# A change to a kernel

A Trainium2 kernel in raw Bass. Each change is traced through the code before it is run; then its result is given, and at the end why.

## The inputs

From the reference program:

~~~python
kernel_name = 'mk_vit_tower_cls_d1_tok_img768_r4_ffe6b0'
~~~

The reference program's inputs, by name, type and shape:

~~~text
x: float32 [8, 3, 128, 128]
cls_tok: float32 [1, 1, 192]
L0_tok_W: float32 [768, 192]
L0_tok_b: float32 [192]
L0_tok_positions: float32 [1, 192, 14, 14]
L0_tok_cls_embedding: float32 [1, 1, 192]
L0_attn_Wqr: float32 [192, 192]
L0_attn_Wqi: float32 [192, 192]
L0_attn_Wkr: float32 [192, 192]
L0_attn_Wki: float32 [192, 192]
L0_attn_Wv: float32 [192, 192]
L0_ffn_attn_q: float32 [4, 192, 768]
L0_ffn_attn_k: float32 [4, 192, 768]
L0_ffn_attn_v: float32 [4, 192, 768]
L0_ffn_attn_o: float32 [4, 768, 192]
L0_ffn_ffn_wi: float32 [4, 192, 768]
L0_ffn_ffn_wo: float32 [4, 768, 192]
L0_ffn_ln1: float32 [4, 192]
L0_ffn_ln2: float32 [4, 192]
L0_ffn_ln_f: float32 [192]
L0_ffn_rel_emb: float32 [32, 12]
L0_ffn_gate_w: float32 [2, 192, 8]
L0_ffn_moe_w1: float32 [2, 8, 192, 768]
L0_ffn_moe_w2: float32 [2, 8, 768, 192]
~~~

## The kernel

This version passes the check below. Parts that the changes do not touch are left out, as marked.

~~~python
from contextlib import ExitStack
import numpy as _np
import concourse.bass as bass
from concourse import mybir
ALU = mybir.AluOpType
ACT = mybir.ActivationFunctionType
AX_X = mybir.AxisListType.X
F32 = mybir.dt.float32
F32R = mybir.dt.float32r
U32 = mybir.dt.uint32
I32 = mybir.dt.int32
B, S = 8, 66
PATCHES = 64
D, TAIL = 192, 64
HALF_B = B // 2
NT = HALF_B * S
H, DK = 12, 64
HC, DC = 12, 16
F = 768
KT = F // 128
LAYERS, EXPERTS = 4, 8
MOE_LAYERS = (1, 3)
PATCH_K = 768 // 128
HG = H // 2
RT, RTN = 3, NT // 3
# ... lines 26 to 32 left out
def stages():
# ... lines 34 to 40 left out
    def split_block(layer, blk):
        yield ("split", None, "w1", layer, blk)
        yield ("split", None, "w2", layer, blk)
    yield ("bias", 0)
    for name in ("emb", "mean"):
        for hf in range(2):
            yield (name, hf, "tokens") if name == "mean" else (name, hf)
    yield ("squares", 0, "complex")
    yield ("norm", 0, "complex", 0)
    yield ("squares", 1, "complex")
# ... lines 51 to 92 stand in the diff
        last = blocks_of(layer) - 1
        if layer not in MOE_LAYERS:
            yield ("qk", 0, layer)
            if layer == 0:
                yield ("mean", 1, "encoder")
                yield ("squares", 1, "encoder")
                beside = [[("norm", "encoder", 0)], [("scale", "encoder", 0), ("squares", "ln1")], [("norm", "ln1", 0)], [("scale", "ln1", 0)]]
# ... lines 100 to 216 left out
class Tally:
    def __init__(self):
        self.n = 0
    def next(self):
        self.n += 1
        return self.n
def vit_tower(nc, patches, tok_w, pos, vecs, wcomplex, wvc, sign, onehot, rel_emb,
              attn_q, attn_k, attn_v, attn_o, ffn_wi, ffn_wo, gate_w, moe_w1, moe_w2, out):
    with ExitStack() as ctx:
        def sb(name, shape, dt=F32):
            return ctx.enter_context(nc.sbuf_tensor(name, shape, dt))
        def sem(name):
            return ctx.enter_context(nc.semaphore(name))
        hT = sb("hT", [128, 2, B * S])
# ... lines 231 to 237 stand in the diff
        xs = [sb(f"xs{i}", [128, 3, NT], F32R) for i in range(2)]
        qk = sb("qk", [128, 2, KT, NT])
# ... lines 240 to 246 stand in the diff
        rs = sb("rs", [RTN, 2, RT])
        newton = sb("newton", [RTN, RT])
        half_bits = sb("half_bits", [RTN, RT], I32)
        rt = sb("rt", [128, NT])
        ident = sb("ident", [128, 128])
        mean_w = sb("mean_w", [128, 128])
        vec = sb("vec", [128, 2, NVEC])
# ... lines 254 to 261 stand in the diff
        topi = sb("topi", [RTN, RT, 8], U32)
        topf = sb("topf", [RTN, RT, 8])
# ... lines 264 to 276 stand in the diff
        wvc_sb, oneh_sb, rel_sb, posT = [cwb[:, B * D + i:B * D + j] for i, j in zip(spare, spare[1:])]
# ... lines 278 to 291 stand in the diff
        pd = banks("pd", 3)
        ps = banks("ps", 2)
        in_tok, in_bias, in_small, in_cx = sem("in_tok"), sem("in_bias"), sem("in_small"), sem("in_cx")
        raw_loaded = [sem("raw_loaded0"), sem("raw_loaded1")]
        cx_hi, cx_split = sem("cx_hi"), sem("cx_split")
        chunk_hi = sem("chunk_hi")
        chunk_split = sem("chunk_split")
        pool_step, dve_step = sem("pool_step"), sem("dve_step")
        consts_ready = sem("consts_ready")
        a_full, a_free = sem("a_full"), sem("a_free")
        d_full, d_free = sem("d_full"), sem("d_free")
        s_full, s_free = sem("s_full"), sem("s_free")
        sq_ready, rs_ready, x_ready = sem("sq_ready"), sem("rs_ready"), sem("x_ready")
        csq_free = sem("csq_free")
        sqrt_ready = sem("sqrt_ready")
        max_ready, sub_ready, exp_ready = sem("max_ready"), sem("sub_ready"), sem("exp_ready")
        rcp_ready, prob_ready = sem("rcp_ready"), sem("prob_ready")
# ... lines 309 to 317 left out
        def chunk_source(kind, layer, i):
            if kind == "qkv":
                return (attn_q, attn_k, attn_v)[i][layer]
            if kind == "o":
                return attn_o[layer]
            if i == 0:
                return (ffn_wi if kind == "w1" else ffn_wo)[layer]
            return (moe_w1 if kind == "w1" else moe_w2)[MOE_LAYERS.index(layer), i - 1]
        def rows_in(kind):
# ... lines 327 to 334 stand in the diff
        def x_ready_after(stage):
            return sum(x[0] == "scale" and x[2] in ("complex", "ln1", "ln2") for x in order[:order.index(stage) + 1])
        def hid_split_after(y_stage):
            hid = ("hid",) + y_stage[1:]
            return 2 * sum(x[0] == "hid" for x in order[:order.index(hid) + 1])
        def probs(u):
            return prob_late[:, u - HALF_B] if HALF_B <= u < B else prob[:, u % HALF_B]
# ... lines 342 to 351 left out
        def _(sp):
            sp.dma_start(oneh_sb, onehot).then_inc(in_bias, 16)
            sp.dma_start(rel_sb, rel_emb).then_inc(in_bias, 16)
            sp.dma_start(tokw_sb[:, :, 0:D], tok_w.rearrange("(k p) n -> p k n", p=128)).then_inc(in_tok, 16)
            sp.dma_start(tokw_sb[:, :, D:256], tok_w.rearrange("(k p) n -> p k n", p=128)[:, :, 128:D]).then_inc(in_tok, 16)
            sp.dma_start(patch_sb, patches.rearrange("(k p) n -> p k n", p=128)).then_inc(in_tok, 16)
            sp.dma_start(rawcx[:, 0, :], wcomplex[0:128]).then_inc(in_cx, 16)
            sp.dma_start(rawcx[0:TAIL, 1, :], wcomplex[128:D]).then_inc(in_cx, 16)
            sp.dma_start(rawcx[TAIL:128, 1, :], wcomplex[128:D]).then_inc(in_cx, 16)
            sp.wait_ge(cx_split, 1)
            for c, (kind, layer, i) in enumerate(chunks):
                if c >= 2:
                    sp.wait_ge(chunk_split, c - 1)
                src = chunk_source(kind, layer, i)
                slot = raw[:, c % 2, :]
                if rows_in(kind):
                    dst = slot.rearrange("p (a n) -> p a n", a=2)
                    sp.dma_start(dst[:, 0, :], src[0:128]).then_inc(raw_loaded[c % 2], 16)
                    sp.dma_start(dst[0:TAIL, 1, :], src[128:D]).then_inc(raw_loaded[c % 2], 16)
                    sp.dma_start(dst[TAIL:128, 1, :], src[128:D]).then_inc(raw_loaded[c % 2], 16)
                else:
                    sp.dma_start(slot[:, 0:KT * D].rearrange("p (k n) -> p k n", k=KT),
                                 src.rearrange("(k p) n -> p k n", p=128)).then_inc(raw_loaded[c % 2], 16)
            for hf in range(2):
                sp.wait_ge(out_ready, hf + 1)
                cols = slice(hf * NT, (hf + 1) * NT)
                sp.dma_start(out[0:128, cols], hT[:, 0, cols]).then_inc(out_done, 16)
                sp.dma_start(out[128:D, cols], hT[0:TAIL, 1, cols]).then_inc(out_done, 16)
            sp.wait_ge(out_done, 64)
        @block.gpsimd
        def _(pool):
            steps, chunk_no, subs, muls = Tally(), Tally(), Tally(), Tally()
# ... lines 384 to 386 left out
            def done(ins):
                ins.then_inc(pool_step, 1)
                pool.wait_ge(pool_step, steps.next())
# ... lines 390 to 395 left out
            diagonal(fold, -TAIL).then_inc(consts_ready, 1)
            for e in range(EXPERTS):
                ins = nc.gpsimd.memset(iota[:, e:e + 1], float(e))
            ins.then_inc(consts_ready, 1)
            def low_parts():
                c = chunk_no.next() - 1
                kind, layer, i = chunks[c]
                pool.wait_ge(chunk_hi, c + 1)
                src, hi, lo = chunk_places(c)
                if not rows_in(kind):
                    done(nc.gpsimd.tensor_tensor(lo[:, :, TAIL:], src[:, :, 0:128], hi[:, :, 0:128].bitcast(F32), ALU.subtract))
                    src, hi, lo = src[:, :, 128:], hi[:, :, 128:], lo[:, :, 0:TAIL]
# ... lines 408 to 421 stand in the diff
                name = stage[0]
                if name == "split":
                    low_parts()
                elif name == "croot":
# ... lines 426 to 433 stand in the diff
                        scale_probs()
                elif name == "scores_end":
                    scale_probs()
        @block.tensor
        def _(pe):
            a_no, d_no, s_no, sq_no, rs_no, cacc_no = (Tally() for _ in range(6))
            def next_bank(banks, tally, free):
                g, n = tally.next() - 1, len(banks)
                if g >= n:
                    pe.wait_ge(free, g - n + 1)
                return banks[g % n]
            def bank_a():
                return next_bank(pa, a_no, a_free)
            def bank_d():
                return next_bank(pd, d_no, d_free)
            def bank_s():
                return next_bank(ps, s_no, s_free)
            def mm(out_ap, lhsT, rhs, first, last):
                return nc.tensor.matmul(out_ap, lhsT, rhs, start=first, stop=last)
            def product(out_ap, pairs, full):
                for n, (lhsT, rhs) in enumerate(pairs):
                    last = mm(out_ap, lhsT, rhs, n == 0, n == len(pairs) - 1)
                last.then_inc(full, 1)
# ... lines 457 to 459 left out
            def column_sums(src, full):
                product(bank_d()[:, 0:NT], [(mean_w[:, :], src[:, 0, :]), (mean_w[0:TAIL, :], src[0:TAIL, 1, :])], full)
            def out_pairs(w, x, part):
                pairs = []
                for k in range(KT):
                    if part == "tail":
                        pairs += [(w[:, k, 128:256], x[:, 0, k]), (w[:, k, 128:256], x[:, 1, k])]
                    else:
                        pairs += [(w[:, k, 0:128], x[:, 0, k]), (w[:, k, 0:128], x[:, 1, k]), (w[:, k, 256:384], x[:, 0, k])]
# ... lines 469 to 490 stand in the diff
            def context(u):
# ... lines 492 to 508 stand in the diff
                        if k in (0, 42):
                            bank = bank_s()
                        at = (k % 42) * H
                        last = mm(bank[0:S, at:at + H], oneh_sb[:, S - 1 - k:2 * S - 1 - k], rel_sb, True, True)
                        if k in (41, S - 1):
                            last.then_inc(s_full, 1)
                elif name == "emb":
                    if hf == 0:
                        pe.wait_ge(in_tok, 48)
                        pe.wait_ge(in_small, 16 * SMALL_LOADS)
                        pe.wait_ge(consts_ready, 2)
                    for a in range(2):
                        cols = slice(hf * HALF_B * PATCHES, (hf + 1) * HALF_B * PATCHES)
# ... lines 522 to 528 stand in the diff
                    bank = bank_d()
                    for r in range(RT):
                        cols = slice(r * RTN, (r + 1) * RTN)
                        mm(bank[0:RTN, r:r + 1], sq[:, 0, cols], mean_w[:, 0:1], True, False)
                        last = mm(bank[0:RTN, r:r + 1], sq[0:TAIL, 1, cols], mean_w[0:TAIL, 0:1], False, True)
                    last.then_inc(d_full, 1)
                elif name == "scale":
                    pe.wait_ge(rs_ready, rs_no.next())
                    bank = bank_d()
                    for r in range(RT):
                        last = mm(bank[:, r * RTN:(r + 1) * RTN], rs[:, hf, r:r + 1].to_broadcast([RTN, 128]),
# ... lines 540 to 550 stand in the diff
                                                     (xn[hf][0:TAIL, 1, cols], wvc_sb[0:TAIL, 1, :])], d_full)
# ... lines 552 to 572 stand in the diff
                    pe.wait_ge(x_ready, x_ready_after(("scale", hf, "ln1", layer)))
                    flush()
                    for i in range(2):
                        pe.wait_ge(chunk_split, chunks_until("qkv", layer, i))
                        for m in range(KT):
                            product(bank_a()[:, 0:NT],
                                    split_pairs(wqkv[:, 0, i], wqkv[:, 1, i], xs[hf], slice(m * 128, (m + 1) * 128)), a_full)
                elif name == "v":
                    b = stage[3]
                    pe.wait_ge(chunk_split, chunks_until("qkv", stage[2], 2))
                    for n in range(2):
                        cols = slice(n * F // 2, (n + 1) * F // 2)
# ... lines 585 to 588 left out
                elif name == "scores":
                    b = stage[3]
                    if b == 0:
                        pe.wait_ge(a_free, groups_after(A_GROUPS, ("qk", hf, stage[2])))
                    cols = slice(b * S, (b + 1) * S)
                    for g in range(2):
                        bank = bank_s()
                        row = slice(DK * g, DK * g + DK)
                        for j in range(HG):
                            last = mm(bank[0:S, j * S:(j + 1) * S], qk[row, 0, j, cols], qk[row, 1, j, cols], True, True)
                        last.then_inc(s_full, 1)
                elif name == "pv":
                    layer, b = stage[2:4]
                    if b == 0:
                        pe.wait_ge(a_free, groups_after(A_GROUPS, ("v", hf, layer, HALF_B - 1)))
# ... lines 604 to 617 left out
                elif name == "logits":
                    g = gate[:, MOE_LAYERS.index(stage[2])]
                    pe.wait_ge(x_ready, x_ready_after(("scale", hf, "ln2", stage[2])))
                    bank = bank_d()
                    for r in range(RT):
                        cols = slice(r * RTN, (r + 1) * RTN)
                        at = slice(r * EXPERTS, (r + 1) * EXPERTS)
                        mm(bank[0:RTN, at], xn[hf][:, 0, cols], g[:, 0, :], True, False)
                        last = mm(bank[0:RTN, at], xn[hf][0:TAIL, 1, cols], g[0:TAIL, 1, :], False, True)
                    last.then_inc(d_full, 1)
                elif name == "cwb":
                    pe.wait_ge(cw_ready, 2 * MOE_LAYERS.index(stage[2]) + hf + 1)
                    for e in range(EXPERTS):
                        bank = bank_a()
                        for r in range(RT):
                            last = mm(bank[:, r * RTN:(r + 1) * RTN], cw[:, hf, r, e:e + 1].to_broadcast([RTN, 128]),
                                      ident[0:RTN, 0:RTN], True, True)
                        last.then_inc(a_full, 1)
                        flush()
                elif name == "hid":
                    layer, blk = stage[2:4]
                    if blk == 0:
                        pe.wait_ge(x_ready, x_ready_after(("scale", hf, "ln2", layer)))
                    pe.wait_ge(chunk_split, chunks_until("w1", layer, blk))
# ... lines 642 to 645 left out
                            flush()
                elif name in ("y_tail", "y_main"):
                    layer, blk = stage[2:4]
                    if name == "y_tail":
                        pe.wait_ge(chunk_split, chunks_until("w2", layer, blk))
                        pe.wait_ge(hid_split, hid_split_after(stage))
# ... lines 652 to 658 stand in the diff
                act.wait_ge(a_full, g + 1)
                return pa[g % len(pa)]
            def copy_a(dst, sign=None):
                src = bank_a()[:, 0:NT]
                if sign is None:
                    nc.scalar.activation(dst, src, ACT.Copy).then_inc(a_free, 1)
                else:
                    nc.scalar.activation(dst, src, ACT.Identity, scale=sign).then_inc(a_free, 1)
            def copy_transposed(g):
                src = bank_a()[0:S, 0:HG * S].rearrange("p (h n) -> p h n", h=HG)
                nc.scalar.activation(probT[:, g], src, ACT.Copy).then_inc(a_free, 1)
            def exps():
                u = subs.next() - 1
                act.wait_ge(sub_ready, u + 1)
                nc.scalar.activation(probs(u), probs(u), ACT.Exp).then_inc(exp_ready, 1)
            def high_part():
                c = chunk_no.next() - 1
                kind, layer, i = chunks[c]
                loads[c % 2] += 48 if rows_in(kind) else 16
                act.wait_ge(raw_loaded[c % 2], loads[c % 2])
                if kind == "qkv" and layer:
                    act.wait_ge(a_full, groups_after(A_GROUPS, ("v", 1, layer - 1, HALF_B - 1)))
# ... lines 681 to 687 stand in the diff
                    act.wait_ge(d_full, groups_after(D_GROUPS, ("y_main", 1) + FFN[ffn_no(layer, i) - 2]))
                src, hi, lo = chunk_places(c)
                nc.scalar.activation(hi, src, ACT.Copy).then_inc(chunk_hi, 1)
            for dst, src in ((vec, vecs), (posT, pos), (wvc_sb, wvc)):
                act.dma_start(dst[:, 0, :], src[0:128]).then_inc(in_small, 16)
                act.dma_start(dst[0:TAIL, 1, :], src[128:D]).then_inc(in_small, 16)
                act.dma_start(dst[TAIL:128, 1, :], src[128:D]).then_inc(in_small, 16)
            act.dma_start(sgn[:, :], sign).then_inc(in_small, 16)
            for m in range(len(MOE_LAYERS)):
                act.dma_start(gate[:, m, 0, :], gate_w[m, 0:128]).then_inc(in_small, 16)
                act.dma_start(gate[0:TAIL, m, 1, :], gate_w[m, 128:D]).then_inc(in_small, 16)
            act.wait_ge(in_cx, 48)
            nc.scalar.activation(wcx[0], rawcx, ACT.Copy).then_inc(cx_hi, 1)
# ... lines 701 to 726 stand in the diff
                    layer, b = stage[2:4]
                    if b == 0 and layer - 1 in MOE_LAYERS:
                        act.wait_ge(d_free, groups_after(D_GROUPS, ("y_main", hf, layer - 1, EXPERTS)))
# ... lines 730 to 736 stand in the diff
                    for m in range(2 * KT):
                        copy_a(qk[:, m // KT, m % KT, :])
                elif name == "split":
                    high_part()
                elif name == "hid":
                    blk = stage[3]
                    for m in range(KT):
# ... lines 744 to 747 left out
                        nc.scalar.activation(hid32[:, n % 2, m % 3, :], bank_a()[:, 0:NT],
                                             ACT.Gelu if blk else ACT.Relu).then_inc(a_free, 1)
                elif name == "logits":
                    act.wait_ge(diff_ready, diff_no.next())
# ... lines 752 to 756 left out
        def _(dve):
            d_no, s_no, steps, maxes, sums = (Tally() for _ in range(5))
            hid_no, eg_no, cacc_no = (Tally() for _ in range(3))
            def done(ins):
                ins.then_inc(dve_step, 1)
                dve.wait_ge(dve_step, steps.next())
            def bank_d():
                g = d_no.next() - 1
                dve.wait_ge(d_full, g + 1)
                return pd[g % len(pd)]
            def bank_s():
                g = s_no.next() - 1
                dve.wait_ge(s_full, g + 1)
                return ps[g % 2]
# ... lines 771 to 782 stand in the diff
                nc.vector.tensor_tensor(z[:, 1, :], x[:, 0, :], z[:, 0, :].bitcast(F32), ALU.subtract)
                nc.vector.tensor_tensor(z[TAIL:128, 2, :], x[TAIL:128, 1, :], z[TAIL:128, 2, :].bitcast(F32),
                                        ALU.subtract).then_inc(x_ready, 1)
            def squares(hf, kind):
                src = xn[hf][:, :, :] if kind in ("complex", "encoder") else half(hT, hf)
                nc.vector.tensor_tensor(sq[:, :, :], src, src, ALU.mult).then_inc(sq_ready, 1)
            def norm(hf, kind):
                centered = kind in ("complex", "encoder")
                nc.vector.tensor_scalar(var[:, :], bank_d()[0:RTN, 0:RT], EPS_LN if centered else EPS_RMS, None,
                                        ALU.add).then_inc(d_free, 1)
                dve.wait_ge(d_free, d_no.n)
# ... lines 794 to 796 left out
                for step in range(3):
                    done(nc.vector.tensor_tensor(newton[:, :], y, y, ALU.mult))
                    done(nc.vector.scalar_tensor_tensor(out=newton[:, :], in0=newton[:, :], scalar=-0.5, in1=var[:, :], op0=ALU.mult, op1=ALU.mult))
                    ins = nc.vector.scalar_tensor_tensor(out=y, in0=newton[:, :], scalar=1.5, in1=y, op0=ALU.add, op1=ALU.mult)
# ... lines 801 to 803 left out
            def scale(hf, kind, layer):
                h = half(hT, hf)
                bank = bank_d()
                if kind in ("complex", "encoder"):
                    r2 = bank[:, 0:NT].unsqueeze(1).to_broadcast([128, 2, NT])
                    dst = xn[hf][:, :, :] if kind == "complex" else h
                    nc.vector.tensor_tensor(dst, xn[hf][:, :, :], r2, ALU.mult).then_inc(d_free, 1)
                    dve.wait_ge(d_free, d_no.n)
# ... lines 812 to 815 left out
                for a in range(2):
                    ins = nc.vector.scalar_tensor_tensor(out=xn[hf][:, a, :], in0=h[:, a, :], scalar=vec[:, a, w_no:w_no + 1],
# ... lines 818 to 845 left out
            def add_part(bank, dst, weight, first, last=False):
                if weight is None:
                    if first:
                        ins = nc.vector.tensor_copy(dst, bank[:, 0:NT])
                    else:
                        ins = nc.vector.tensor_tensor(dst, bank[:, 0:NT], dst, ALU.add)
# ... lines 852 to 856 left out
                ins = nc.vector.tensor_tensor(dst, dst, rt[:, :], ALU.add)
                if last:
                    ins.then_inc(cacc_ready, 1)
                    dve.wait_ge(cacc_ready, cacc_no.next())
                else:
                    done(ins)
            for stage in order:
                name, hf = stage[0:2]
                if name == "bias":
                    for k0, k1 in ((0, 42), (42, S)):
                        bank = bank_s()
                        nc.vector.tensor_copy(bias[:, :, k0:k1], bank[0:S, 0:(k1 - k0) * H].rearrange("p (k h) -> p h k", h=H)).then_inc(s_free, 1)
                elif name == "emb":
                    if hf == 0:
                        dve.wait_ge(in_small, 16 * SMALL_LOADS)
                        dve.wait_ge(consts_ready, 2)
                    h = half(hT, hf)
                    for a in range(2):
# ... lines 875 to 877 left out
                        nc.vector.scalar_tensor_tensor(out=hb[:, :, 2:S], in0=bank[:, 0:HALF_B * PATCHES].rearrange("p (b s) -> p b s", b=HALF_B),
                                                       scalar=vec[:, a, 2:3], in1=posT[:, a, :].unsqueeze(1).to_broadcast([128, HALF_B, PATCHES]),
                                                       op0=ALU.add, op1=ALU.add).then_inc(d_free, 1)
                elif name == "mean":
                    h = half(hT, hf)
                    dve.wait_ge(d_free, d_no.n)
# ... lines 884 to 886 left out
                    for a in range(2):
                        ins = nc.vector.scalar_tensor_tensor(out=xn[hf][:, a, :], in0=bank[:, 0:NT], scalar=-1.0, in1=h[:, a, :],
                                                             op0=ALU.mult, op1=ALU.add)
                    ins.then_inc(d_free, 1)
                    dve.wait_ge(d_free, d_no.n)
                elif name == "squares":
                    squares(hf, stage[2])
                elif name == "norm":
# ... lines 895 to 933 stand in the diff
                                                bias[:, heads, :], ALU.add).then_inc(s_free, 1)
                    dve.wait_ge(s_free, s_no.n)
                    max_of(u)
                    if b:
                        sum_of()
                elif name == "scores_end":
                    sum_of()
                elif name == "pv":
                    w = wide[hf][:, :, :, stage[3] * S:(stage[3] + 1) * S]
                    src = bank_d()[:, 0:KT * S].rearrange("p (k n) -> p k n", k=KT)
                    done(nc.vector.tensor_copy(w[:, 0], src))
                    nc.vector.tensor_tensor(w[:, 1], src, w[:, 0].bitcast(F32), ALU.subtract).then_inc(d_free, 1)
# ... lines 946 to 951 left out
                elif name == "hid":
                    for r in range(2):
                        n = hid_no.next() - 1
                        dve.wait_ge(a_free, groups_after(A_GROUPS, stage) - 3 * (1 - r))
# ... lines 956 to 958 left out
                elif name in ("y_tail", "y_main"):
                    layer, blk = stage[2:4]
                    weight = cwb_of(hf, blk - 1) if blk else None
                    if blk == 1 and name == "y_tail":
                        dve.wait_ge(a_free, groups_after(A_GROUPS, ("cwb", hf, layer)))
# ... lines 964 to 972 left out
def kernel(**inputs):
# ... lines 974 to 1002 left out
    for name in _INS:
        a = _np.ascontiguousarray(arrays[name])
        feed[f"in_{name}_dram"] = a
        args.append(nc.dram_tensor(f"in_{name}_dram", a.shape, mybir.dt.from_np(a.dtype), kind="ExternalInput").ap())
    args.append(nc.dram_tensor("out_dram", (D, B * S), mybir.dt.float32, kind="ExternalOutput").ap())
# ... lines 1008 to 1010 left out
~~~

## The check

Each version is built for the chip and then run in the instruction-level simulator with its race detector on. The run must end, and the outputs must be finite and agree with the reference within bounds. A version can fail by a data race, a semaphore race, a deadlock, NaN or inf, wrong values, a read of memory that it has not written, or a refusal by the build. The simulator fills memory that was never written with NaN and refuses most reads of bytes that still belong to an earlier tile.

## Change 1, to the kernel above

~~~diff
--- before.py
+++ after.py
@@ -51,42 +51,51 @@
     yield ("norm", 1, "complex", 0)
     yield ("scale", 0, "complex", 0)
     yield ("scale", 1, "complex", 0)
-    yield ("cproj", 0)
+    for part in range(3):
+        yield ("cproj", 0, part)
+    yield ("split", None, "qkv", 0, 0)
     for b in range(HALF_B):
         yield ("cscores", 0, b)
-    yield ("split", None, "qkv", 0, 0)
-    yield ("split", None, "qkv", 0, 1)
-    yield ("cproj", 1)
+        if b < 3:
+            yield ("cproj", 1, b)
+        if b == 1:
+            yield ("split", None, "qkv", 0, 1)
     yield ("croot", 0)
+    yield ("cvals", 0)
+    yield ("cvals", 1)
+    yield ("split", None, "qkv", 0, 2)
     for b in range(HALF_B):
         yield ("cscores", 1, b)
-    yield ("cexp", 0)
-    yield ("split", None, "qkv", 0, 2)
+    yield ("croot", 1)
+    for b in range(HALF_B):
+        yield ("cexp", 0, b)
+    yield ("ctp", 0, 0)
+    yield ("cexp", 1, 0)
+    yield ("ctp", 0, 1)
     yield ("cpv", 0, 0)
+    yield ("cexp", 1, 1)
+    yield ("ctp", 0, 2)
     yield ("cpv", 0, 1)
-    yield ("ctr", 0, 0)
-    yield ("croot", 1)
+    yield ("cexp", 1, 2)
+    yield ("ctp", 0, 3)
     yield ("cpv", 0, 2)
-    yield ("ctr", 0, 1)
+    yield ("cexp", 1, 3)
     yield ("cpv", 0, 3)
-    yield ("ctr", 0, 2)
-    yield ("cexp", 1)
-    yield ("ctr", 0, 3)
-    yield ("cpv", 1, 0)
     yield ("mean", 0, "encoder")
     yield ("squares", 0, "encoder")
-    yield ("cpv", 1, 1)
+    yield ("ctp", 1, 0)
     yield ("norm", 0, "encoder", 0)
-    yield ("ctr", 1, 0)
-    yield ("cpv", 1, 2)
+    yield ("ctp", 1, 1)
+    yield ("cpv", 1, 0)
     yield ("scale", 0, "encoder", 0)
     yield ("squares", 0, "ln1")
-    yield ("ctr", 1, 1)
+    yield ("ctp", 1, 2)
     yield ("norm", 0, "ln1", 0)
+    yield ("cpv", 1, 1)
+    yield ("ctp", 1, 3)
+    yield ("scale", 0, "ln1", 0)
+    yield ("cpv", 1, 2)
     yield ("cpv", 1, 3)
-    yield ("ctr", 1, 2)
-    yield ("scale", 0, "ln1", 0)
-    yield ("ctr", 1, 3)
     yield ("split", None, "o", 0, 0)
     yield from split_block(0, 0)
     for layer in range(LAYERS):
@@ -231,7 +240,7 @@
         h1T = sb("h1T", [128, 2, B * S])
         wqkv = sb("wqkv", [128, 2, 3, 2, F], F32R)
         wo = sb("wo", [128, KT, 2 * D], F32R)
-        w1 = [sb(f"w1_{i}", [128, 2, 2, F], F32R) for i in range(2)]
+        w1_1 = sb("w1_1", [128, 2, 2, F], F32R)
         w2 = [sb(f"w2_{i}", [128, KT, 2 * D], F32R) for i in range(2)]
         raw = sb("raw", [128, 2, 2 * F])
         xn = [sb(f"xn{i}", [128, 2, NT]) for i in range(2)]
@@ -240,7 +249,6 @@
         vtok = sb("vtok", [128, B, F])
         prob = sb("prob", [S, HALF_B, H, S])
         probT = sb("probT", [S, 2, HG, S])
-        wide = [sb(f"wide{i}", [128, 2, KT, NT], F32R) for i in range(2)]
         bias = sb("bias", [S, H, S])
         sq = sb("sq", [128, 2, NT])
         var = sb("var", [RTN, RT])
@@ -254,8 +262,8 @@
         sgn = sb("sgn", [128, 1])
         cacc = sb("cacc", [128, 2, NT])
         fold = sb("fold", [128, 128])
-        mx = sb("mx", [S, HALF_B, H])
-        rc = sb("rc", [S, HALF_B, H])
+        mx = sb("mx", [S, B, H])
+        rc = sb("rc", [S, B, H])
         gate = sb("gate", [128, len(MOE_LAYERS), 2, EXPERTS])
         lg = sb("lg", [RTN, RT, EXPERTS])
         top = sb("top", [RTN, RT, 8])
@@ -264,13 +272,19 @@
         gsc = sb("gsc", [RTN, RT, 4])
         cw = sb("cw", [RTN, 2, RT, EXPERTS])
         iota = sb("iota", [RTN, EXPERTS])
+        with nc.sbuf_tensor("cq_late", [128, 3, 3, NT], F32) as cq_late, \
+                nc.sbuf_tensor("vc", [S, B, HC // 2, 3, DC], F32) as vc, \
+                nc.sbuf_tensor("csq", [S, 2, 2, 3, 2 * S], F32) as csq, \
+                nc.sbuf_tensor("probT_late", [S, 2, HG, S], F32) as probT_late:
+            pass
+        w1 = [sb("w1_0", [128, 2, 2, F], F32R), w1_1]
+        wide = [sb(f"wide{i}", [128, 2, KT, NT], F32R) for i in range(2)]
         hid32 = qk[:, :, :, :].rearrange("p a k n -> p (a k) n")[:, 0:6, :].rearrange("p (r m) n -> p r m n", r=2)
         cwb = vtok[:, :, :].rearrange("p b n -> p (b n)")
         CWB_AT = HALF_B * F
         def cwb_of(hf, e):
             at = hf * CWB_AT + e * NT
             return cwb[:, at:at + NT]
-        vc = cwb[0:S, 0:B * D].rearrange("p (b n) -> p b n", b=B)
         patch_sb = cwb[:, HALF_B * F:B * F].rearrange("p (k n) -> p k n", k=PATCH_K)
         tokw_sb = cwb[:, 0:2 * F].rearrange("p (k n) -> p k n", k=PATCH_K)
         spare = [0, 2 * D, 2 * D + 2 * S, 2 * D + 2 * S + H, 2 * D + 2 * S + H + 2 * PATCHES]
@@ -278,14 +292,13 @@
         wvc_sb = wvc_sb.rearrange("p (a n) -> p a n", a=2)
         oneh_sb, rel_sb = oneh_sb[0:32], rel_sb[0:32]
         posT = posT.rearrange("p (a n) -> p a n", a=2)
-        ctok = cwb[0:S, B * D + spare[-1]:B * D + spare[-1] + 2 * 256].rearrange("p (r n) -> p r n", r=2)
         prob_late = cwb[0:S, B * F - HALF_B * H * S:B * F].rearrange("p (b h n) -> p b h n", b=HALF_B, h=H)
         wcx = [w1[1][:, :, :, :].rearrange("p x a n -> p (x a n)")[:, 0:2 * WC].rearrange("p (a n) -> p a n", a=2),
                w2[1][:, :, :].rearrange("p k n -> p (k n)")[:, 0:2 * WC].rearrange("p (a n) -> p a n", a=2)]
         rawcx = raw[:, :, :].rearrange("p s n -> p (s n)")[:, 0:2 * WC].rearrange("p (a n) -> p a n", a=2)
         qk_flat = qk[:, :, :, :].rearrange("p a k n -> p (a k n)")
-        cq = qk_flat[:, 0:9 * NT].rearrange("p (g m n) -> p g m n", g=3, m=3)
-        csq = qk_flat[0:S, 9 * NT:12 * NT].rearrange("p (r h n) -> p r h n", r=2, h=3)
+        cq = [qk_flat[:, 0:9 * NT].rearrange("p (g m n) -> p g m n", g=3, m=3), cq_late]
+        probTs = [probT, probT_late]
         def banks(name, n):
             return [ctx.enter_context(nc.psum_tensor(f"{name}{i}", [128, 512], F32)) for i in range(n)]
         pa = banks("pa", 3)
@@ -327,8 +340,8 @@
             return kind in ("qkv", "w1")
         def chunks_until(kind, layer, i):
             return chunks.index((kind, layer, i)) + 1
-        A_GROUPS = {"cproj": 9, "cpv": 2, "qk": 2 * KT, "v": 2, "pv": 2, "hid": KT, "cwb": EXPERTS}
-        D_GROUPS = {"emb": 2, "mean": 1, "norm": 1, "scale": 1, "cproj": HALF_B, "cpv": 1, "ctr": 1, "pv": 1,
+        A_GROUPS = {"cproj": 3, "cscores": 2, "qk": 2 * KT, "v": 2, "pv": 2, "hid": KT, "cwb": EXPERTS}
+        D_GROUPS = {"emb": 2, "mean": 1, "norm": 1, "scale": 1, "cvals": HALF_B, "ctp": 2, "cpv": 1, "pv": 1,
                     "o_tail": 1, "o_main": 1, "fold": 1, "logits": 1, "y_tail": 1, "y_main": 1}
         def groups_after(table, stage):
             return sum(table.get(x[0], 0) for x in order[:order.index(stage) + 1])
@@ -408,14 +421,15 @@
                 nc.gpsimd.tensor_tensor(lo, src, hi.bitcast(F32), ALU.subtract).then_inc(chunk_split, 1)
             def sub_max():
                 u = subs.next() - 1
-                p, m = probs(u), mx[:, u % HALF_B]
+                p, m = probs(u), mx[:, u % B]
                 pool.wait_ge(max_ready, u + 1)
                 nc.gpsimd.tensor_tensor(p, p, m.unsqueeze(2).to_broadcast([S, H, S]), ALU.subtract).then_inc(sub_ready, 1)
             def scale_probs():
                 u = muls.next() - 1
-                p, r = probs(u), rc[:, u % HALF_B]
+                p, r = probs(u), rc[:, u % B]
                 pool.wait_ge(rcp_ready, u + 1)
                 nc.gpsimd.tensor_tensor(p, p, r.unsqueeze(2).to_broadcast([S, H, S]), ALU.mult).then_inc(prob_ready, 1)
+            nc.gpsimd.memset(vc[:, :, :, :, :], 0.0).then_inc(consts_ready, 1)
             pool.wait_ge(cx_hi, 1)
             nc.gpsimd.tensor_tensor(wcx[1], rawcx, wcx[0].bitcast(F32), ALU.subtract).then_inc(cx_split, 1)
             for stage in order:
@@ -426,8 +440,7 @@
                     for b in range(HALF_B):
                         sub_max()
                 elif name == "cexp":
-                    for b in range(HALF_B):
-                        scale_probs()
+                    scale_probs()
                 elif name == "scores":
                     sub_max()
                     if stage[3]:
@@ -469,22 +482,17 @@
                 return pairs
             def half_cols(hf):
                 return slice(hf * NT, (hf + 1) * NT)
-            def transposes(u, g):
-                bank = bank_a()
+            def transposes(u, g, bank, full):
                 for j in range(HG):
                     last = nc.tensor.transpose(bank[0:S, j * S:(j + 1) * S], probs(u)[:, g * HG + j, :], ident[0:S, 0:S])
-                last.then_inc(a_full, 1)
-                return a_no.n
+                last.then_inc(full, 1)
             def values(u, g, bank, ready):
                 pe.wait_ge(a_free, ready)
                 for j in range(HG):
                     h = g * HG + j
-                    if u < B:
-                        last = mm(bank[0:S, h * DC:(h + 1) * DC], probT[:, g, j, :], vc[:, u, h * DC:(h + 1) * DC], True, True)
-                    else:
-                        at = DK * (h % 2)
-                        last = mm(bank[at:at + DK, (h // 2) * S:(h // 2 + 1) * S], vtok[0:S, u % B, h * DK:(h + 1) * DK],
-                                  probT[:, g, j, :], True, True)
+                    at = DK * (h % 2)
+                    last = mm(bank[at:at + DK, (h // 2) * S:(h // 2 + 1) * S], vtok[0:S, u % B, h * DK:(h + 1) * DK],
+                              probT[:, g, j, :], True, True)
                 if g == 1:
                     last.then_inc(d_full, 1)
             waiting = []
@@ -492,17 +500,19 @@
                 pe.wait_ge(prob_ready, u + 1)
                 if len(waiting) == 2:
                     values(*waiting.pop(0))
-                ready = transposes(u, 0)
+                transposes(u, 0, bank_a(), a_full)
                 flush()
                 bank = bank_d()
-                waiting.extend([(u, 0, bank, ready), (u, 1, bank, transposes(u, 1))])
+                waiting.append((u, 0, bank, a_no.n))
+                transposes(u, 1, bank_a(), a_full)
+                waiting.append((u, 1, bank, a_no.n))
             def flush():
                 while waiting:
                     values(*waiting.pop(0))
             pe.wait_ge(in_bias, 32)
             for stage in order:
                 name, hf = stage[0:2]
-                if name in D_GROUPS and name not in ("pv", "cpv"):
+                if name in D_GROUPS and name != "pv":
                     flush()
                 if name == "bias":
                     for k in range(S):
@@ -522,7 +532,7 @@
                         product(bank_d()[:, 0:HALF_B * PATCHES],
                                 [(tokw_sb[:, k, a * 128:(a + 1) * 128], patch_sb[:, k, cols]) for k in range(PATCH_K)], d_full)
                 elif name == "mean":
-                    pe.wait_ge(d_free, groups_after(D_GROUPS, ("emb", hf) if stage[2] == "tokens" else ("ctr", hf, HALF_B - 1)))
+                    pe.wait_ge(d_free, groups_after(D_GROUPS, ("emb", hf) if stage[2] == "tokens" else ("cpv", hf, HALF_B - 1)))
                     column_sums(hT[:, :, half_cols(hf)], d_full)
                 elif name == "norm":
                     pe.wait_ge(sq_ready, sq_no.next())
@@ -540,11 +550,13 @@
                                   ident[0:RTN, 0:RTN], True, True)
                     last.then_inc(d_full, 1)
                 elif name == "cproj":
-                    pe.wait_ge(x_ready, x_ready_after(("scale", hf, "complex", 0)))
-                    if hf == 0:
-                        pe.wait_ge(cx_split, 1)
-                    for m in range(9):
+                    if stage[2] == 0:
+                        pe.wait_ge(x_ready, x_ready_after(("scale", hf, "complex", 0)))
+                        if hf == 0:
+                            pe.wait_ge(cx_split, 1)
+                    for m in range(3 * stage[2], 3 * stage[2] + 3):
                         product(bank_a()[:, 0:NT], split_pairs(wcx[0], wcx[1], xs[hf], slice(m * 128, (m + 1) * 128)), a_full)
+                elif name == "cvals":
                     for b in range(HALF_B):
                         cols = slice(b * S, (b + 1) * S)
                         product(bank_d()[0:S, 0:D], [(xn[hf][:, 0, cols], wvc_sb[:, 0, :]),
@@ -552,21 +564,32 @@
                 elif name == "cscores":
                     b = stage[2]
                     if b == 0:
-                        pe.wait_ge(a_free, groups_after(A_GROUPS, ("cproj", hf)))
+                        pe.wait_ge(a_free, groups_after(A_GROUPS, ("cproj", hf, 2)))
                     cols = slice(b * S, (b + 1) * S)
-                    for g in range(4):
-                        bank = bank_s()
-                        row = slice(32 * g, 32 * g + 32)
+                    for first, bank, full in ((0, bank_s, s_full), (2, bank_a, a_full)):
+                        pair = [bank(), bank()]
                         for j in range(3):
-                            last = mm(bank[0:S, j * 2 * S:(j + 1) * 2 * S], cq[row, 0, j, cols], cq[row, 1:3, j, cols], True, True)
-                        last.then_inc(s_full, 1)
+                            for g in range(2):
+                                row = slice(32 * (first + g), 32 * (first + g) + 32)
+                                last = mm(pair[g][0:S, j * 2 * S:(j + 1) * 2 * S], cq[hf][row, 0, j, cols], cq[hf][row, 1:3, j, cols], True, True)
+                                if j == 2:
+                                    last.then_inc(full, 1)
+                elif name == "ctp":
+                    u = hf * HALF_B + stage[2]
+                    pe.wait_ge(prob_ready, u + 1)
+                    for g in range(2):
+                        transposes(u, g, bank_d(), d_full)
                 elif name == "cpv":
-                    context(hf * HALF_B + stage[2])
-                elif name == "ctr":
-                    pe.wait_ge(d_free, groups_after(D_GROUPS, ("cpv",) + stage[1:]))
+                    u = hf * HALF_B + stage[2]
+                    pe.wait_ge(d_free, groups_after(D_GROUPS, ("ctp",) + stage[1:]))
                     bank = bank_d()
                     for a in range(2):
-                        last = nc.tensor.transpose(bank[:, a * S:(a + 1) * S], ctok[:, stage[2] % 2, a * 128:(a + 1) * 128], ident[0:S, 0:S])
+                        for odd in range(2):
+                            for c in range(4):
+                                q = 4 + c % 2 if a else c
+                                h = 2 * q + odd
+                                last = mm(bank[32 * c:32 * c + 32, a * S:(a + 1) * S], vc[:, u, q, odd:odd + 2, :],
+                                          probTs[u % 2][:, h // HG, h % HG, :], odd == 0, odd == 1)
                     last.then_inc(d_full, 1)
                 elif name == "qk":
                     layer = stage[2]
@@ -652,7 +675,7 @@
                     product(bank_d()[:, 0:NT], out_pairs(w2[ffn_no(layer, blk) % 2], wide[hf], name[2:]), d_full)
         @block.scalar
         def _(act):
-            a_no, s_no, subs, hid_no, diff_no, chunk_no = (Tally() for _ in range(6))
+            a_no, s_no, pair_no, subs, hid_no, diff_no, chunk_no = (Tally() for _ in range(7))
             loads = [0, 0]
             def bank_a():
                 g = a_no.next() - 1
@@ -681,7 +704,7 @@
                 elif kind == "o" and layer:
                     act.wait_ge(d_full, groups_after(D_GROUPS, ("o_main", 1, layer - 1)))
                 elif kind in ("w1", "w2") and ffn_no(layer, i) == 1:
-                    act.wait_ge(a_full, groups_after(A_GROUPS, ("cproj", 1)))
+                    act.wait_ge(a_full, groups_after(A_GROUPS, ("cproj", 1, 2)))
                 elif kind == "w1" and ffn_no(layer, i) >= 2:
                     act.wait_ge(a_full, groups_after(A_GROUPS, ("hid", 1) + FFN[ffn_no(layer, i) - 2]))
                 elif kind == "w2" and ffn_no(layer, i) >= 2:
@@ -701,26 +724,31 @@
             for stage in order:
                 name, hf = stage[0:2]
                 if name == "cproj":
-                    if hf == 0:
+                    if hf == 0 and stage[2] == 0:
                         act.wait_ge(in_small, 16 * SMALL_LOADS)
-                    for m in range(9):
-                        copy_a(cq[:, m // 3, m % 3, :], sgn[:, 0:1] if m >= 6 else None)
+                    for j in range(3):
+                        copy_a(cq[hf][:, stage[2], j, :], sgn[:, 0:1] if stage[2] == 2 else None)
                 elif name == "cscores":
-                    for g in range(4):
-                        n = s_no.next() - 1
-                        act.wait_ge(s_full, 2 + n + 1)
+                    for pair in range(2):
+                        n = pair_no.next() - 1
                         if n >= 2:
                             act.wait_ge(csq_free, n - 1)
-                        nc.scalar.activation(csq[:, n % 2], ps[n % 2][0:S, 0:6 * S].rearrange("p (h n) -> p h n", h=3),
-                                             ACT.Square).then_inc(s_free, 1)
+                        for g in range(2):
+                            if pair == 0:
+                                k = s_no.next() - 1
+                                act.wait_ge(s_full, 2 + k + 1)
+                                bank, free = ps[k % 2], s_free
+                            else:
+                                bank, free = bank_a(), a_free
+                            nc.scalar.activation(csq[:, n % 2, g], bank[0:S, 0:6 * S].rearrange("p (j n) -> p j n", j=3),
+                                                 ACT.Square).then_inc(free, 1)
                 elif name == "croot":
                     for b in range(HALF_B):
                         u = hf * HALF_B + b
-                        act.wait_ge(csq_free, 4 * (u + 1))
+                        act.wait_ge(csq_free, 2 * (u + 1))
                         nc.scalar.activation(probs(u), probs(u), ACT.Sqrt, scale=1.0 / DC).then_inc(sqrt_ready, 1)
                 elif name == "cexp":
-                    for b in range(HALF_B):
-                        exps()
+                    exps()
                 elif name == "scores_end" or name == "scores" and stage[3]:
                     exps()
                 elif name == "v":
@@ -730,7 +758,7 @@
                     for n in range(2):
                         nc.scalar.activation(vtok[0:S, hf * HALF_B + b, n * F // 2:(n + 1) * F // 2], bank_a()[0:S, 0:F // 2],
                                              ACT.Copy).then_inc(a_free, 1)
-                elif name in ("cpv", "pv"):
+                elif name == "pv":
                     copy_transposed(0)
                     copy_transposed(1)
                 elif name == "qk":
@@ -771,12 +799,12 @@
             def half(t, hf):
                 return t[:, :, hf * NT:(hf + 1) * NT]
             def max_of(u):
-                nc.vector.tensor_reduce(mx[:, u % HALF_B], probs(u), AX_X, ALU.max).then_inc(max_ready, 1)
+                nc.vector.tensor_reduce(mx[:, u % B], probs(u), AX_X, ALU.max).then_inc(max_ready, 1)
             def sum_of():
                 u = sums.next() - 1
                 dve.wait_ge(exp_ready, u + 1)
-                done(nc.vector.tensor_reduce(rc[:, u % HALF_B], probs(u), AX_X, ALU.add))
-                nc.vector.reciprocal(rc[:, u % HALF_B], rc[:, u % HALF_B]).then_inc(rcp_ready, 1)
+                done(nc.vector.tensor_reduce(rc[:, u % B], probs(u), AX_X, ALU.add))
+                nc.vector.reciprocal(rc[:, u % B], rc[:, u % B]).then_inc(rcp_ready, 1)
             def split_x(hf):
                 x, z = xn[hf], xs[hf]
                 done(nc.vector.tensor_copy(z[:, 0:3:2, :], x[:, :, :]))
@@ -895,39 +923,44 @@
                     norm(hf, stage[2])
                 elif name == "scale":
                     scale(hf, *stage[2:])
-                elif name == "cproj":
+                elif name == "cvals":
+                    if hf == 0:
+                        dve.wait_ge(consts_ready, 3)
                     for b in range(HALF_B):
                         bank = bank_d()
-                        nc.vector.tensor_copy(vc[:, hf * HALF_B + b, :], bank[0:S, 0:D]).then_inc(d_free, 1)
+                        nc.vector.tensor_copy(vc[:, hf * HALF_B + b, :, 0:3:2, :],
+                                              bank[0:S, 0:D].rearrange("p (q x c) -> p q x c", q=HC // 2, x=2)).then_inc(d_free, 1)
                 elif name == "cscores":
-                    b = stage[2]
-                    for g in range(4):
-                        n = hf * 16 + b * 4 + g
-                        dve.wait_ge(s_free, 2 + n + 1)
-                        c = csq[:, n % 2]
-                        nc.vector.tensor_tensor(probs(hf * HALF_B + b)[:, g:H:4, :], c[:, :, 0:S], c[:, :, S:2 * S],
+                    u = hf * HALF_B + stage[2]
+                    heads = probs(u).rearrange("p (j g) n -> p g j n", g=4)
+                    for pair in range(2):
+                        if pair == 0:
+                            dve.wait_ge(s_free, 2 + 2 * (u + 1))
+                        else:
+                            dve.wait_ge(a_free, groups_after(A_GROUPS, stage))
+                        c = csq[:, pair]
+                        nc.vector.tensor_tensor(heads[:, 2 * pair:2 * pair + 2], c[:, :, :, 0:S], c[:, :, :, S:2 * S],
                                                 ALU.add).then_inc(csq_free, 1)
-                    s_no.n += 4
+                    s_no.n += 2
                 elif name == "croot":
                     for b in range(HALF_B):
                         u = maxes.next() - 1
                         dve.wait_ge(sqrt_ready, u + 1)
                         max_of(u)
                 elif name == "cexp":
-                    for b in range(HALF_B):
-                        sum_of()
+                    sum_of()
+                elif name == "ctp":
+                    u = hf * HALF_B + stage[2]
+                    for g in range(2):
+                        nc.vector.tensor_copy(probTs[u % 2][:, g], bank_d()[0:S, 0:HG * S].rearrange("p (j n) -> p j n", j=HG)).then_inc(d_free, 1)
                 elif name == "cpv":
-                    src, dst = bank_d(), ctok[:, stage[2] % 2, :]
-                    nc.vector.tensor_copy(dst[:, 0:D], src[0:S, 0:D])
-                    nc.vector.tensor_copy(dst[:, D:256], src[0:S, 128:D]).then_inc(d_free, 1)
-                elif name == "ctr":
                     h = half(hT, hf)[:, :, stage[2] * S:(stage[2] + 1) * S]
                     nc.vector.tensor_tensor(h, bank_d()[:, 0:2 * S].rearrange("p (a n) -> p a n", a=2), h, ALU.add).then_inc(d_free, 1)
                 elif name == "scores":
                     b = stage[3]
                     u = maxes.next() - 1
-                    last = ("pv", 1 - hf, stage[2] - (1 - hf), b) if stage[2] or hf else ("cpv", 0, b)
-                    dve.wait_ge(a_full, groups_after(A_GROUPS, last))
+                    if stage[2] or hf:
+                        dve.wait_ge(a_full, groups_after(A_GROUPS, ("pv", 1 - hf, stage[2] - (1 - hf), b)))
                     for g in range(2):
                         heads = slice(g, H, 2)
                         nc.vector.tensor_tensor(prob[:, b, heads, :], bank_s()[0:S, 0:HG * S].rearrange("p (h n) -> p h n", h=HG),
~~~

### Trace

1. Hunks in order.
- `stages()`: `cproj` in three parts, `cvals` new, `ctr` gone, `ctp` new, `cexp` per image.
- Buffers: `w1_0` and `wide` move to the end, above the released `cq_late`, `vc`, `csq`, `probT_late`; `mx` and `rc` go from 4 to 8 images; `ctok` goes.
- `cq` becomes a list and `probTs` is new.
- Group tables: `cproj` 3, `cscores` 2 on A; `cvals` 4, `ctp` 2 on D.
- Pool: modulus B, a memset of `vc` raising `consts_ready`, one `scale_probs` per `cexp`.
- PE: `transposes` takes bank and semaphore; `cscores` uses two S and two A banks; `ctp` and `cpv` are rewritten.
- ACT: `csq` by pairs. DVE: new `cvals`, `cscores`, `ctp`, `cpv`; the `a_full` wait in the first `scores` goes.

2. Overlay bytes per partition. `cq_late` is 9·264·4 = 9504, at 0–9504. `vc` is 8·1152 = 9216, at 9504–18720. `csq` is 6336, to 25056. `probT_late` is 3168, to 28224. Afterwards `w1_0` takes 0–12288, `wide0` 12288–24960, `wide1` 24960–37632. All sizes are multiples of 32, so the layout holds with that padding.

3. Does the total fit? The big tensors: hT and h1T 8448, wqkv 36864, wo 9216, w1 24576, w2 18432, raw 12288, xn 4224, xs 6336, qk 12672, vtok 24576, prob 12672, probT 3168, wide 25344, bias 3168, sq 2112, rt 1056, ident, mean_w and fold 1536, cacc 2112, mx and rc 768, gate 128. The sum is 209,696. The small tables with `vec` add about 1–1.5 KB, NVEC being left out. The Trainium skill's SBUF page leaves about 208 KiB = 212,992 usable. The growth is only 384 bytes; it fits for a moderate NVEC.

4. Who overwrites `cq_late` first? ACT's high part of the layer-0 w1 chunk, for which the printed branches show no wait at `ffn_no` 0. The high half is index 0 (as in `split_pairs(wqkv[:, 0, i], wqkv[:, 1, i]...)`; `chunk_places` is left out), bytes 0–6144. The PE readers are `cscores` 1, whose banks ACT itself evacuated after `s_full` and `a_full`, before that split in its own order. Ordered.

5. Who overwrites `vc`? Pool's low part at 6144–12288 reaches `vc` bytes 0–2784: images 0, 1 and the start of 2 (2304–3456). No printed wait of Pool's names `cpv`. Pool's preceding stage is `("cexp", 1, 3)`: `pool.wait_ge(rcp_ready, u + 1)` with u = 7, so 8. DVE raises the eighth in `cexp 1 3`, which follows `cpv 0 2` in the stage order, where `bank_d()` waited for PE's matmuls. PE completes in order, so images 0 to 2 have been read. Image 3 starts at 9504+3456 = 12960, beyond 12288. The margin is exact but it holds.

6. `wide0` and `wide1` are first written by DVE at `pv` of layer 0, after DVE's own `d_full` wait for `cpv 1 3`. Every `vc` and `probT_late` read is then complete; `csq` was last read by DVE itself, and DVE has since waited in `croot 1` on `sqrt_ready`, which ACT raises after its `csq_free` wait. Ordered.

7. `probTs[u % 2]`: DVE writes u=2 in `ctp 0 2`, after its `cpv 0 0` waited on PE's reads of u=0. u=3 follows `cpv 0 1`; u=4 and u=5 follow `cpv 0 3`; u=6 follows `cpv 1 0`; u=7 follows `cpv 1 1`. PE reads only after `d_free` reaches the `ctp` count. ACT's later `probT` writes wait for an `a_full` raised after all of these on PE.

8. Values in `cpv`. Slots are (even, zero, odd). `odd=0` takes even+zero and `odd=1` zero+odd, 32 stationary columns; h = 2q+odd lands on features 32q…32q+31. For a=1, q is 4,5,4,5, which gives the duplicate tail in `hT[:, 1]`. The old code duplicated it through `dst[:, D:256]`. For bits: within a quadrant the order is start, accumulate, then the a=1 start, which clears bits but leaves the a=0 data, per the Trainium skill's PSUM page. All four quadrants are written before DVE reads 128 partitions. Zeros come from the Pool memset; DVE waits `consts_ready` 3 before its copy, so the order memset, copy, PE read holds.

9. Does a third `consts_ready` increment disturb the waits for 2? All printed increments are Pool's, and the third sits behind the iota one on the same queue. The waits for 2 keep their meaning.

10. `cscores` trips. u=0: S groups 2 and 3 need `s_free` 1 and 2; both are taken before either matmul, so DVE's bias increments precede ACT's. ACT k=0,1 wait `s_full` 3 and 4; DVE waits `s_free` 4, then the A count. Slot `n % 2` equals `pair`. u=1: n=2 waits `csq_free` 1, n=3 waits 2. u=7: n=15 waits 14, and `croot` waits 16, the total. Head order: `"p (j g) n -> p g j n"` gives h=4j+g, as `g:H:4` did. Operands have three free dims, which a three-pattern `tensor_tensor` carries. Row tiles: within one `cscores` stage each bank receives one row group only, g=0 and g=1 going to different banks, and a bank's next turn follows PE's `free` wait in `next_bank`, so the row-tile collision rule is met.

11. Progress. PE at `ctp 0 0` needs `prob_ready` 1: Pool has finished `croot 1` and scales after DVE's `cexp 0 0`. Mid: `ctp 1 0` needs 5, raised after DVE's `cexp 1 0`, earlier in every queue. Last: 8 at `ctp 1 3`. D banks rotate with DVE taking 2, 2, 1 in the same order as PE. `cvals` waits while DVE sits in `croot 0`, which needs only ACT, whose `csq_free` supply is already issued. `chunk_split` for chunk 2 follows Pool's `croot 0`, whose maxima come from DVE's preceding work. No cycle.

12. The removed wait in `scores` for layer 0, hf 0: `prob[:, b]` was read by `ctp 0 b`, and DVE waited on its `d_full`. `mx` and `rc` reuse at u=8 comes after DVE has seen PE consume u=0, which followed Pool's scaling. `prob_late` overlaps `vtok` image 3 onward; ACT writes that only after an `a_full` raised behind `ctp 1 x` on PE. Closed.

13. Remaining legality: the Pool memset is in SBUF; `vc` and `probT` are fp32 on both operands; output starts 0/32/64/96 are legal column tiles. The stationary operand `odd:odd+2` is 32 contiguous elements, though a builder check on its extra dimension cannot be seen here.

14. Weighing: no fault is found. The riskiest new access is Pool's low part of w1 over `vc` images 0 to 2, closed by `pool.wait_ge(rcp_ready, u + 1)` at u=7 behind DVE's `cpv 0 2`. The residual doubt is the left-out `chunk_places` and the space total. The forecast is a pass.

Verdict before the run: it passes the check (chance of passing: 82 in 100).

### Result

The version passed the check. It also gave the right result on a Trainium2 chip.

## Why change 1 passed

A near version failed with a data race:

~~~text
RaceCondition: Single-core race (core 0)
WRITE(mx) without proper synchronization with prior op READ(mx) which is Pool instruction #25, but this WRITE is only synchronized with Pool instructions through #23.
Prior Instruction I-280 :  PL TensorTensor wait:S[max_ready]>=1 out=[dt.float32@prob_set:[[3168, 66], [1, 792]]] in=[dt.float32@prob_set:[[3168, 66], [1, 792]], dt.float32@mx_set:[[48, 66], [1, 12], [0, 66]]] op=AluOpType.subtract  update:S[sub_ready]++1
Current Instruction I-8915 : DVE TensorReduce wait:S[sqrt_ready]>=5 out=[dt.float32@mx_set:[[48, 66], [1, 12]]] in=[dt.float32@vtok_set+2976:[[6144, 66], [66, 12], [1, 66]]] op=AluOpType.max axis=AxisListType.X  update:S[max_ready]++1
~~~

From that version to this one:

~~~diff
--- before.py
+++ after.py
@@ -263,6 +263,6 @@
         cacc = sb("cacc", [128, 2, NT])
         fold = sb("fold", [128, 128])
-        mx = sb("mx", [S, HALF_B, H])
-        rc = sb("rc", [S, HALF_B, H])
+        mx = sb("mx", [S, B, H])
+        rc = sb("rc", [S, B, H])
         gate = sb("gate", [128, len(MOE_LAYERS), 2, EXPERTS])
         lg = sb("lg", [RTN, RT, EXPERTS])
@@ -422,10 +422,10 @@
             def sub_max():
                 u = subs.next() - 1
-                p, m = probs(u), mx[:, u % HALF_B]
+                p, m = probs(u), mx[:, u % B]
                 pool.wait_ge(max_ready, u + 1)
                 nc.gpsimd.tensor_tensor(p, p, m.unsqueeze(2).to_broadcast([S, H, S]), ALU.subtract).then_inc(sub_ready, 1)
             def scale_probs():
                 u = muls.next() - 1
-                p, r = probs(u), rc[:, u % HALF_B]
+                p, r = probs(u), rc[:, u % B]
                 pool.wait_ge(rcp_ready, u + 1)
                 nc.gpsimd.tensor_tensor(p, p, r.unsqueeze(2).to_broadcast([S, H, S]), ALU.mult).then_inc(prob_ready, 1)
@@ -800,10 +800,10 @@
                 return t[:, :, hf * NT:(hf + 1) * NT]
             def max_of(u):
-                nc.vector.tensor_reduce(mx[:, u % HALF_B], probs(u), AX_X, ALU.max).then_inc(max_ready, 1)
+                nc.vector.tensor_reduce(mx[:, u % B], probs(u), AX_X, ALU.max).then_inc(max_ready, 1)
             def sum_of():
                 u = sums.next() - 1
                 dve.wait_ge(exp_ready, u + 1)
-                done(nc.vector.tensor_reduce(rc[:, u % HALF_B], probs(u), AX_X, ALU.add))
-                nc.vector.reciprocal(rc[:, u % HALF_B], rc[:, u % HALF_B]).then_inc(rcp_ready, 1)
+                done(nc.vector.tensor_reduce(rc[:, u % B], probs(u), AX_X, ALU.add))
+                nc.vector.reciprocal(rc[:, u % B], rc[:, u % B]).then_inc(rcp_ready, 1)
             def split_x(hf):
                 x, z = xn[hf], xs[hf]
~~~

The new stage list runs `("croot", 0)` and `("croot", 1)` before any `("cexp", ...)`. So DVE takes the maxima of images 4 to 7 with no stage between that makes it wait on Pool's subtractions of images 0 to 3.

In `croot` DVE waits only on ACT: `dve.wait_ge(sqrt_ready, u + 1)`. With four slots, image 4 would reuse the slot of image 0, which Pool's `sub_max` may still be reading. The line that keeps it right is `mx = sb("mx", [S, B, H])` with `mx[:, u % B]`: images 0 to 7 get eight slots.

The near version shows exactly this. Its `mx_set` row is 48 elements, four images of 12 heads. The `TensorReduce` with `wait:S[sqrt_ready]>=5` (image 4) writes the bytes that Pool's `TensorTensor` with `wait:S[max_ready]>=1` (image 0) reads, and DVE is synchronized with Pool only through #23, not #25.

In the kernel before the change, DVE's `sum_of` in `("cexp", 0)` came before `("croot", 1)`; its `exp_ready` wait follows ACT's `sub_ready` wait, which protected the four slots.

Reuse at image 8 comes after DVE has passed `cexp` for image 0, hence after Pool's subtraction. The rule comes from the message and the code.

The trace in hindsight. The forecast was right. The deciding place, `mx` within the two `croot` stages, was hardly traced: step 1 lists "`mx` and `rc` go from 4 to 8 images", and step 12 treats only reuse at u=8, never why images 4 to 7 need their own slots. Step 14 named another access as the riskiest.

Step 5's bytes recount: 12288 − 9504 = 2784, within image 2, and image 3 starts at 12960.

Step 12 is right in "`prob_late` overlaps `vtok` image 3 onward": it starts at 8·768 − 4·12·66 = 2976 elements, as the message's `vtok_set+2976` shows, which lies in image 3 (2304 to 3071), so the words hold. Step 5 is inexact in "Pool's preceding stage is `("cexp", 1, 3)`": Pool runs `("split", None, "o", 0, 0)` between it and the w1 split, but the order that step 5 needs still holds.

Steps 4, 5 and 13 rested on left-out lines or unseen builder rules. The pass settles the space and build doubts.

To carry over. When stages are reordered so that a producer runs through a second half before the first half is consumed, check each per-image scratch indexed modulo the half, including the small ones like `mx`, for a wait that orders the reuse after the other engine's read.
